# A change to a kernel

A Trainium2 kernel in raw Bass. Each change is traced through the code before it is run; then its result is given, and at the end why.

## The inputs

From the reference program:

~~~python
kernel_name = 'mk_metaformer_d1_conv_nhwc128_r4_95fa12'
_drawn_inputs = setup_inputs
def setup_inputs(seed: int=0):
    np.random.seed(seed)
    _w = jnp.asarray
    def _rec_inputs():
        import jax
        import jax.numpy as jnp
        _gk = jax.random.key(seed)
        x = -0.000125 + 0.9999 * jax.random.normal(jax.random.fold_in(_gk, 1), (16, 32, 32, 32), jnp.float32)
        return x
    x = _rec_inputs()
    def _L0_conv_setup():
        import jax, jax.numpy as jnp
        import numpy as np
        N, C, H, W = (16, 32, 32, 32)
        key = jax.random.key(seed)
        ks = jax.random.split(key, 11)
        u = lambda k, shape: jax.random.uniform(k, shape, jnp.float32, 0.1, 0.9)
        return {'x': jax.random.normal(ks[0], (N, C, H, W), jnp.float32), 'Wq': jax.random.normal(ks[1], (C, C), jnp.float32) / np.float32(np.sqrt(C)), 'Wk': jax.random.normal(ks[2], (C, C), jnp.float32) / np.float32(np.sqrt(C)), 'Wv': jax.random.normal(ks[3], (C, C), jnp.float32) / np.float32(np.sqrt(C)), 'rq': u(ks[4], (C, H, H)), 'rk': u(ks[5], (C, H, H)), 'rv': u(ks[6], (C, H, H)), 'Gq': u(ks[7], (1,)), 'Gk': u(ks[8], (1,)), 'Gv1': u(ks[9], (1,)), 'Gv2': u(ks[10], (1,))}
    _L0_conv_all = _L0_conv_setup()
    _L0_conv_in = {k: v for k, v in _L0_conv_all.items() if k in ('Wq', 'Wk', 'Wv', 'rq', 'rk', 'rv', 'Gq', 'Gk', 'Gv1', 'Gv2')}
    del _L0_conv_all
    def _L0_ffn_setup():
        import jax, jax.numpy as jnp
        import numpy as np
        BN_EPS = 1e-05
        key = jax.random.key(seed)
        k1, k2, k3 = jax.random.split(key, 3)
        B, T, I, H = (16, 512, 32, 32)
        x = jax.random.normal(k1, (B, T, I), dtype=jnp.float32)
        W = jax.random.normal(k2, (H, I), dtype=jnp.float32) * (1.0 / np.sqrt(I))
        V = jnp.linalg.qr(jax.random.normal(k3, (H, H), dtype=jnp.float32))[0]
        gamma = jnp.ones((H,), dtype=jnp.float32)
        beta = jnp.zeros((H,), dtype=jnp.float32)
        return {'x': x, 'W': W, 'V': V, 'gamma': gamma, 'beta': beta}
    _L0_ffn_all = _L0_ffn_setup()
    _L0_ffn_in = {k: v for k, v in _L0_ffn_all.items() if k in ('W', 'V', 'gamma', 'beta')}
    del _L0_ffn_all
    return {'x': x, 'L0_conv_Wq': _L0_conv_in['Wq'], 'L0_conv_Wk': _L0_conv_in['Wk'], 'L0_conv_Wv': _L0_conv_in['Wv'], 'L0_conv_rq': _L0_conv_in['rq'], 'L0_conv_rk': _L0_conv_in['rk'], 'L0_conv_rv': _L0_conv_in['rv'], 'L0_conv_Gq': _L0_conv_in['Gq'], 'L0_conv_Gk': _L0_conv_in['Gk'], 'L0_conv_Gv1': _L0_conv_in['Gv1'], 'L0_conv_Gv2': _L0_conv_in['Gv2'], 'L0_ffn_W': _L0_ffn_in['W'], 'L0_ffn_V': _L0_ffn_in['V'], 'L0_ffn_gamma': _L0_ffn_in['gamma'], 'L0_ffn_beta': _L0_ffn_in['beta']}
def setup_inputs(seed=0):
    import zlib
    import numpy as np
    out = dict(_drawn_inputs(seed))
    spreads = {'L0_ffn_gamma': (1.0, 0.6), 'L0_ffn_beta': (0.0, 0.456)}
    factors = {'L0_conv_rq': 3.801, 'L0_conv_rk': 6.431}
    for name, (base, spread) in spreads.items():
        noise = np.random.default_rng([zlib.crc32(name.encode()), seed]).standard_normal(out[name].shape)
        drawn = base * np.exp(spread * noise) if base else spread * noise
        out[name] = jnp.asarray(drawn.astype(out[name].dtype))
    for name, factor in factors.items():
        out[name] = (out[name] * factor).astype(out[name].dtype)
    return out
~~~

## The kernel

This version passes the check below. Parts that the changes do not touch are left out, as marked.

~~~python
from contextlib import ExitStack
import concourse.bass as bass
from concourse import mybir
P = 128
G = 4
Q = 4
C = 32
COLS = Q * C * C
IMG = C * C
BANK = 512
ROWS = 4
STREAMS = 4
SEG = C // STREAMS
GROUPS = SEG // ROWS
UNITS = 2 * Q
HALF = C // 2
PIECES4 = C // ROWS
CHUNKS = 4
RUN = 2
WARM = 9
ROUNDS = WARM + SEG
SEGMENTS = C * STREAMS
LN_PARTS = [(0, 0, 16), (0, 16, 16), (1, 0, 32), (2, 0, 32), (3, 0, 32)]
ON_DVE = [(0, 3), (1, 1), (1, 3), (2, 1), (2, 3)]
PIECES = [(0, 4), (4, 2), (6, 2)]
STORES = [(0, 0, 4), (2, 4, 4)]
AGREE = 2.0 ** -18
LN1_EPS = 1e-6
LN2_EPS = 1e-5
BN_EPS = 1e-5
ALU = mybir.AluOpType
ACT = mybir.ActivationFunctionType
# ... lines 33 to 35 left out
AX_X = mybir.AxisListType.X
def metaformer_kernel(nc, x, Wq, Wk, Wv, rq, rk, rv, Gq, Gk, Gv1, Gv2, W, V, gamma, beta, out):
# ... lines 38 to 40 left out
    with ExitStack() as ctx:
        def sb(name, shape, dt=F32):
            return ctx.enter_context(nc.sbuf_tensor(name, shape, dt))
        def sem(name):
            return ctx.enter_context(nc.semaphore(name))
# ... lines 46 to 67 left out
        first_sums = att_tile[:, 0:Q * BANK].rearrange("p (q i j) -> p q i j", q=Q, i=HALF)
# ... lines 69 to 71 left out
        wx_q = att_tile[:, :].rearrange("p (i q c) -> p i q c", i=C, q=Q)
# ... lines 73 to 76 left out
        square = sb("square", [P, 2, IMG])
# ... lines 78 to 91 left out
        nought = sb("nought", [P, C])
        ones = sb("ones", [P, 1])
        blank = sb("blank", [P, BANK], BF16)
        bn = sb("bn", [P, UNITS, 6])
        bnv = sb("bnv", [P, 8])
        std, scl, shift = (bnv[:, k:k + 1] for k in range(5, 8))
        from_half = sb("from_half", [P, 2])
# ... lines 99 to 101 left out
        bn_eps = sb("bn_eps", [P, 1])
# ... lines 103 to 107 left out
        ps = ctx.enter_context(nc.psum_tensor("ps", [P, 8, BANK], F32))
# ... lines 109 to 113 left out
        u_product u_half rel_product rel_ready score_a score_b_low score_b_high score_sum score_max score_shifted
        score_exp weight_sum weight_recip weights weights_dve wsum_product early_product early_ready value_product value_ready
        relv_product relv_ready first_sums x2_added x2_ready t_sum t_mean t_centred t_squared t_sum2 t_std t_rstd t_norm
        t_turned wx_product wx_ready bn_part bn_group  bn_mean bn_mean_s bn_off bn_spread
        bn_var bn_std bn_rstd bn_scale bn_shift half_product first_beta first_shift seeded_act
        warm_zero warmed seeded preact state turned_back added_dve added_pool stored
        diff_d diff_sum agreed agree_count flag
        f_marked f_start f_seeded f_preact f_state f_turned""".split()
        S = {n: sem(n) for n in names}
        block = ctx.enter_context(nc.Block())
        def bank(k):
            return ps[:, k, :]
        def group(g):
            return slice(C * g, C * (g + 1))
        SCORE_A, SCORE_B = 2, 0
        SIDE = [6, 7]
        R_BANK = 0
        EARLY_BANKS = [0, 1, 6, 7]
        EARLY = len(EARLY_BANKS)
        WSUM_BANK = [0, 4]
        WX_BANK = [2, 3]
        def wait_y(eng, q):
            if q in (1, 2):
                eng.wait_ge(S["y_ready_pool"], q)
            else:
                eng.wait_ge(S["y_ready_dve"], {0: 2, 3: 3}[q])
        def in_pairs(t):
            return t.rearrange("p (b jp i t) -> p b i jp t", b=2, i=HALF, t=RUN)
        def by_pairs(t):
            return t.rearrange("p i (jp t) -> p i jp t", t=RUN)
        def recip_of(n):
            return soft[:, 1, n // 2, HALF * (n % 2):HALF * (n % 2 + 1)].unsqueeze(2).unsqueeze(3).broadcast_to([P, HALF, C // RUN, RUN])
        def wait_weights(eng, n):
            eng.wait_ge(S["weights_dve" if n % 2 else "weights"], 2 * (n // 2 + 1))
        def unit(t, k):
            return t[:, k % Q, HALF * (k // Q):HALF * (k // Q + 1), :]
        def by_row(t, k):
            return t[:, HALF * (k // Q):HALF * (k // Q + 1), k % Q, :]
        def side_bank(n):
            return bank(SIDE[n % 2])
        def ln_scale(eng, n, done):
            q, row, k = LN_PARTS[n]
            eng.tensor_tensor(y[:, q, row:row + k, :], centred[:, q, row:row + k, :],
                              stat[:, 3, q, row:row + k].unsqueeze(2).broadcast_to([P, k, C]),
                              ALU.mult).then_inc(S[done], 1)
        def round_row(t):
            return (t - WARM) % SEG
        def side(t):
            return ((t - WARM) // SEG) % 2
        def state_out(t, r):
            if t >= WARM:
                return states[:, SEG * r + round_row(t), :, :]
            return warm[:, side(t), r, :, 1:C + 1]
        def state_in(t, r):
            if round_row(t) == 0:
                return start_state(side(t - 1), r)
            return state_out(t - 1, r)
        def start_state(k, r):
            if r == 0:
                return warm[:, k, STREAMS - 1, :, 0:C]
            return warm[:, k, r - 1, :, 1:C + 1]
        def order(t):
            moved = (t - WARM) // SEG - (-WARM) // SEG
            return [(moved + i) % STREAMS for i in range(STREAMS)]
        def count(t, r):
            return STREAMS * t + order(t).index(r) + 1
        STORED = 16 * len(STORES) * STREAMS
        FINAL_SIDE = side(WARM - 1)
        WARM_BANK = 0
        SEEDS = []
# ... lines 184 to 187 left out
        SEED_OF = [None] + [n for n, (t, k) in enumerate(SEEDS) for _ in range(k)]
        def rec_bank(t, r):
            return 2 * r + round_row(t) // ROWS
        def rec_slot(t, r):
            k = round_row(t) % ROWS
            return ps[:, rec_bank(t, r), P * k:P * (k + 1)]
        def seed_place(n, r):
            t, k = SEEDS[n]
            row, at = SEG * r + round_row(t), round_row(t) % ROWS
            return (bank(rec_bank(t, r))[:, P * at:P * (at + k)],
                    wx[:, row:row + k, :].rearrange("p i m -> p (i m)"))
        WARM_BANK = rec_bank(1, order(1)[-1])
        ACT_SEEDED = [(0, order(1)[-1])]
        DVE_SEEDED = [(n, r) for n in range(len(SEEDS)) for r in order(SEEDS[n][0]) if (n, r) not in ACT_SEEDED]
        def wait_seeded(eng, n, r):
            if (n, r) in ACT_SEEDED:
                eng.wait_ge(S["seeded_act"], ACT_SEEDED.index((n, r)) + 1)
            else:
                eng.wait_ge(S["seeded"], DVE_SEEDED.index((n, r)) + 1)
        def added_on_dve(n, r):
            return (n, order(WARM).index(r)) in ON_DVE
        ADDS = [(n, r) for n in range(len(PIECES)) for r in order(WARM)]
        def wait_added(eng, n, r):
            for own in (True, False):
                before = [k for k, a in enumerate([a for a in ADDS if added_on_dve(*a) == own]) if a[1] == r and a[0] <= n]
                if before:
                    eng.wait_ge(S["added_dve"] if own else S["added_pool"], before[-1] + 1)
        @block.sync
        def _(sp):
            def load_x(n):
                q, row, k = LN_PARTS[n]
                sp.dma_start(xin[:, q, row:row + k, :].rearrange("p i j -> p (i j)"),
                             x_dram[q][:, C * row:C * (row + k)]).then_inc(S[f"x_in{n}"], 16)
            def load_small(k, w, done):
                sp.dma_start(wsmall[:, k, :], bass.AP(w.tensor, 0, [[0, G], [C, C], [1, C]])).then_inc(S[done], 16)
            def load_gate(k, gate, done):
                sp.dma_start(gates[:, k:k + 1], bass.AP(gate.tensor, 0, [[0, P], [1, 1]])).then_inc(S[done], 16)
            def spread_y(q):
                sp.wait_ge(S["y_turned_act"], 2 * (q + 1))
                sp.wait_ge(S[f"spread_zero{q}"], 2 if q in (0, 3) else 1)
                for g in range(G):
                    sp.dma_start(spread4[group(g), q, g, :], turned_y[q][group(g), :]).then_inc(S[f"y_in{q}"], 16)
            def spread_att(n):
                wait_weights(sp, n)
                half, gs = n // 2, slice(2 * (n % 2), 2 * (n % 2) + 2)
                sp.wait_ge(S["score_b_high" if half else "score_a"], 1)
                sp.wait_ge(S["rel_product"], PIECES4 // 2 * (half + 1))
                for q in range(Q):
                    sp.dma_start(spread4[group(q), gs, q, BANK * half:BANK * (half + 1)],
                                 rel_tile[group(q), IMG * n:IMG * (n + 1)].rearrange("p (g k) -> p g k", g=2)
                                 ).then_inc(S[f"att_in{half}"], 16)
# ... lines 239 to 277 left out
        def turn_back(row, k, r):
            rows = slice(SEG * r + row, SEG * r + row + k)
            at = P * (SEG * r + row)
            return nc.vector.transpose(back[:, at:at + P * k].rearrange("p (q i j) -> p i q j", q=Q, i=k),
                                       states[:, rows, :, :])
        def add_back(eng, row, k, r):
            rows = slice(SEG * r + row, SEG * r + row + k)
            at = P * (SEG * r + row)
            return eng.tensor_tensor(result[:, :, rows, :], back[:, at:at + P * k].rearrange("p (q i j) -> p q i j", q=Q, i=k),
                                     x2[:, :, rows, :], ALU.add)
        @block.gpsimd
        def _(pool):
# ... lines 290 to 294 left out
            def ln_centre(n):
                q = LN_PARTS[n][0]
                pool.wait_ge(S["ln_sum"], n + 1)
                nc.gpsimd.tensor_scalar(stat[:, 1, q, :], stat[:, 0, q, :], 1.0 / C, None, ALU.mult).then_inc(S["ln_mean"], 1)
                pool.wait_ge(S["ln_mean"], q)
                nc.gpsimd.tensor_tensor(centred[:, q, :, :], xin[:, q, :, :], stat[:, 1, q, :].unsqueeze(2).broadcast_to([P, C, C]),
                                        ALU.subtract).then_inc(S["ln_centred"], 1)
# ... lines 302 to 310 left out
            nc.gpsimd.memset(w_bd[:, :, :], 0.0).then_inc(S["zeros"], 1)
            pool.wait_ge(S["zeros"], 1)
            pool.wait_ge(S["wv_set"], 1)
            for g in range(G):
                nc.gpsimd.tensor_copy(w_bd[group(g), :, group(g)], wturned[group(g), :, :]).then_inc(S["w_set"], 1)
            pool.wait_ge(S["w_set"], G)
            nc.gpsimd.memset(average[:, :, :], 0.0).then_inc(S["zeros"], 1)
            nc.gpsimd.memset(ln2_eps[:, :], LN2_EPS).then_inc(S["eps2_set"], 1)
            nc.gpsimd.memset(bn_eps[:, :], BN_EPS).then_inc(S["bn_eps_set"], 1)
            nc.gpsimd.memset(ones[:, :], 1.0).then_inc(S["ones_set"], 1)
            nc.gpsimd.memset(blank[:, :], 0.0).then_inc(S["blank_set"], 1)
            nc.gpsimd.memset(warm[:, :, :, :, :], 0.0).then_inc(S["warm_zero"], 1)
            pool.wait_ge(S["zeros"], 2)
            for k in range(1 - G, G):
                nc.gpsimd.affine_select(out=average[:, :, :], in_=average[:, :, :], compare_op=ALU.not_equal,
                                        fill=1.0 / G, base=C * k, pattern=[[-C, G], [-1, C]],
                                        channel_multiplier=1).then_inc(S["average_set"], 1)
                pool.wait_ge(S["average_set"], k + G)
            def shift_scores(n):
                pool.wait_ge(S["score_max"], n + 1)
                nc.gpsimd.tensor_tensor(att_m[:, n, :, :], att_m[:, n, :, :],
                                        soft[:, 0, n, :].unsqueeze(2).broadcast_to([P, C, C]),
                                        ALU.subtract).then_inc(S["score_shifted"], 1)
            def weigh(n):
                pool.wait_ge(S["weight_recip"], n + 1)
                for g in range(2):
                    nc.gpsimd.tensor_tensor(turned_att[:, n, g, :, :, :], by_pairs(att[:, n, g, :, :]), recip_of(2 * n + g), ALU.mult
                                            ).then_inc(S["weights"], 1)
# ... lines 339 to 342 left out
            shift_scores(3)
            weigh(2)
            def sums_add(k):
                pool.wait_ge(S["first_sums"], k + 1)
                nc.gpsimd.tensor_tensor(unit(x2, k), first_sums[:, k, :, :], unit(x2, k), ALU.add).then_inc(S["x2_added"], 1)
            def centre(k):
                pool.wait_ge(S["t_sum"], k + 1)
                nc.gpsimd.tensor_scalar(stat2[:, 1, k, :], stat2[:, 0, k, :], 1.0 / C, None, ALU.mult).then_inc(S["t_mean"], 1)
                pool.wait_ge(S["t_mean"], k + 1)
                nc.gpsimd.tensor_tensor(unit(x2n, k), unit(x2, k), stat2[:, 1, k, :].unsqueeze(2).broadcast_to([P, HALF, C]),
                                        ALU.subtract).then_inc(S["t_centred"], 1)
            def scale(k):
                pool.wait_ge(S["t_rstd"], k + 1)
                pool.wait_ge(S["t_squared"], k + 1)
                nc.gpsimd.tensor_tensor(unit(x2n, k), unit(x2n, k), stat2[:, 3, k, :].unsqueeze(2).broadcast_to([P, HALF, C]),
                                        ALU.mult).then_inc(S["t_norm"], 1)
            sums_add(0)
            sums_add(1)
            sums_add(2)
            centre(0)
            sums_add(3)
            centre(1)
            centre(2)
            scale(0)
            centre(3)
            scale(1)
            scale(2)
            centre(4)
            scale(3)
            centre(5)
            centre(6)
            scale(4)
            centre(7)
            scale(5)
            scale(6)
            scale(7)
            for n, r in ADDS:
                if not added_on_dve(n, r):
                    pool.wait_ge(S["turned_back"], ADDS.index((n, r)) + 1)
                    add_back(nc.gpsimd, *PIECES[n], r).then_inc(S["added_pool"], 1)
        @block.scalar
        def _(act):
# ... lines 385 to 400 left out
            def ln_std(n):
                q, row, k = LN_PARTS[n]
                act.wait_ge(S["ln_sum2"], n + 1)
                act.wait_ge(S["eps1_set"], 1)
                nc.scalar.activation(stat[:, 3, q, row:row + k], stat[:, 2, q, row:row + k], ACT.Sqrt,
                                     bias=ln1_eps[:, :], scale=1.0 / C).then_inc(S["ln_std"], 1)
            def spread_out(k, at):
                act.wait_ge(S["gates_in"], 32)
                act.wait_ge(S["wqk_in"], 32)
                nc.scalar.activation(spread[group(k), :].rearrange("p (g c) -> p g c", g=G),
                                     wsmall[group(k), at, :].unsqueeze(1).broadcast_to([C, G, C]), ACT.Identity,
                                     scale=gates[group(k), k:k + 1]).then_inc(S["w_spread"], 1)
            def u_half(q, k):
                act.wait_ge(S["u_product"], 2 * q + k + 1)
                nc.scalar.copy(u_tile[:, IMG * q + BANK * k:IMG * q + BANK * (k + 1)], bank(SIDE[k])).then_inc(S["u_half"], 1)
            def rel_out(n):
                rows = slice(ROWS * (n % 4), ROWS * (n % 4 + 1))
                act.wait_ge(S["rel_product"], n + 1)
                nc.scalar.copy(rel[:, n // 4, :, rows, :], side_bank(n).rearrange("p (i g j) -> p g i j", i=ROWS, g=G)
                               ).then_inc(S["rel_ready"], 1)
            def score_exp(n):
                act.wait_ge(S["score_shifted"], n + 1)
                nc.scalar.activation(att_tile[:, IMG * n:IMG * (n + 1)], att_tile[:, IMG * n:IMG * (n + 1)], ACT.Exp
                                     ).then_inc(S["score_exp"], 1)
            def value_out(n):
                act.wait_ge(S["value_product"], n - EARLY + 1)
                nc.scalar.copy(v_tile[:, BANK * n:BANK * (n + 1)], bank(n)).then_inc(S["value_ready"], 1)
            def turn_y(q):
                wait_y(act, q)
                if q == 2:
                    act.wait_ge(S["r_product"], 1)
                if q == 3:
                    act.wait_ge(S["y_in0"], 16 * G)
                for b in range(2):
                    nc.scalar.copy(in_pairs(turned_y[q])[:, b], by_pairs(y[:, q, HALF * b:HALF * (b + 1), :])).then_inc(S["y_turned_act"], 1)
# ... lines 436 to 485 left out
            nc.scalar.preload_act_table(ACT.Sqrt)
            def sums_out(k):
                act.wait_ge(S["wsum_product"], 1)
                act.wait_ge(S["relv_ready"], 4)
                nc.scalar.copy(first_sums[:, k, :, :], ps[:, 0:4, :].rearrange("p b (j q i) -> p q i (b j)", q=Q, i=HALF)[:, k]
                               ).then_inc(S["first_sums"], 1)
            def t_square(k):
                act.wait_ge(S["t_centred"], k + 1)
                if k >= 2:
                    act.wait_ge(S["t_sum2"], k - 1)
                nc.scalar.activation(square[:, k % 2, 0:BANK].rearrange("p (i j) -> p i j", j=C),
                                     unit(x2n, k), ACT.Square).then_inc(S["t_squared"], 1)
            def t_std(k):
                act.wait_ge(S["t_sum2"], k + 1)
                act.wait_ge(S["eps2_set"], 1)
                nc.scalar.activation(stat2[:, 3, k, :], stat2[:, 2, k, :], ACT.Sqrt,
                                     bias=ln2_eps[:, :], scale=1.0 / C).then_inc(S["t_std"], 1)
            def wx_out(k):
                act.wait_ge(S["wx_product"], k + 1)
                if k >= UNITS - 2:
                    act.wait_ge(S["bn_part"], k + 1)
                nc.scalar.copy(by_row(wx_q, k), bank(WX_BANK[k % 2]).rearrange("p (i c) -> p i c", c=C)).then_inc(S["wx_ready"], 1)
            sums_out(0)
            sums_out(1)
            sums_out(2)
            sums_out(3)
            t_square(0)
            t_std(0)
            t_square(1)
            t_square(2)
            t_std(1)
            t_std(2)
            t_square(3)
            t_std(3)
            wx_out(0)
            t_square(4)
            t_std(4)
            t_square(5)
            t_square(6)
            wx_out(1)
            t_std(5)
            t_square(7)
            wx_out(2)
            t_std(6)
            wx_out(3)
            t_std(7)
            wx_out(4)
            wx_out(5)
            wx_out(6)
            wx_out(7)
            act.wait_ge(S["bn_var"], 1)
            act.wait_ge(S["bn_eps_set"], 1)
            nc.scalar.activation(std, ps[:, 7, 1:2], ACT.Sqrt, bias=bn_eps[:, :]).then_inc(S["bn_std"], 1)
            nc.scalar.activation(table_load[:, :], bn_eps[:, :], ACT.Sigmoid)
            act.wait_ge(S["bn_shift"], 1)
            def act_seeds(n):
                for m, r in ACT_SEEDED:
                    if m == n:
                        if rec_bank(SEEDS[n][0], r) == WARM_BANK:
                            act.wait_ge(S["warmed"], 1)
                        out, rows = seed_place(n, r)
                        nc.scalar.activation(out, rows, ACT.Identity, bias=shift, scale=scl
                                             ).then_inc(S["seeded_act"], 1)
# ... lines 549 to 572 left out
        def _(dve):
            nc.vector.memset(spread4[:, 0, 0:2, :], 0.0).then_inc(S["spread_zero0"], 1)
            def ln_sum(n):
                q, row, k = LN_PARTS[n]
                rows = slice(row, row + k)
                dve.wait_ge(S[f"x_in{n}"], 16)
                nc.vector.tensor_reduce(stat[:, 0, q, rows], xin[:, q, rows, :], AX_X, ALU.add).then_inc(S["ln_sum"], 1)
            def ln_centre(n):
                q, row, k = LN_PARTS[n]
                rows = slice(row, row + k)
                dve.wait_ge(S["ln_sum"], n + 1)
                nc.vector.scalar_tensor_tensor(out=centred[:, q, rows, :],
                                               in0=stat[:, 0, q, rows].unsqueeze(2).broadcast_to([P, k, C]), scalar=-1.0 / C,
                                               in1=xin[:, q, rows, :], op0=ALU.mult, op1=ALU.add).then_inc(S["ln_centred_dve"], 1)
            def ln_sum2(n):
                q, row, k = LN_PARTS[n]
                dve.wait_ge(S["ln_squared"], n + 1)
                nc.vector.tensor_reduce(stat[:, 2, q, row:row + k],
                                        square[:, n % 2, 0:C * k].rearrange("p (i j) -> p i j", j=C),
                                        AX_X, ALU.add).then_inc(S["ln_sum2"], 1)
            def ln_rstd(n):
                q, row, k = LN_PARTS[n]
                dve.wait_ge(S["ln_std"], n + 1)
                nc.vector.reciprocal(stat[:, 3, q, row:row + k], stat[:, 3, q, row:row + k]).then_inc(S["ln_rstd"], 1)
            def ln_out(n):
                dve.wait_ge(S["ln_rstd"], n + 1)
                ln_scale(nc.vector, n, "y_ready_dve")
# ... lines 600 to 622 left out
            def early_out(n):
                dve.wait_ge(S["early_product"], n + 1)
                nc.vector.tensor_copy(v_tile[:, BANK * n:BANK * (n + 1)], bank(EARLY_BANKS[n])).then_inc(S["early_ready"], 1)
# ... lines 626 to 641 left out
            def score_max(n):
                dve.wait_ge(S["score_sum"], n + 1)
                nc.vector.tensor_reduce(soft[:, 0, n, :], att_m[:, n, :, :], AX_X, ALU.max).then_inc(S["score_max"], 1)
            def weight_sum(n):
                dve.wait_ge(S["score_exp"], n + 1)
                nc.vector.tensor_reduce(soft[:, 1, n, :], att_m[:, n, :, :], AX_X, ALU.add).then_inc(S["weight_sum"], 1)
                dve.wait_ge(S["weight_sum"], n + 1)
                nc.vector.reciprocal(soft[:, 1, n, :], soft[:, 1, n, :]).then_inc(S["weight_recip"], 1)
            def relv_out(n):
                rows = slice(ROWS * n, ROWS * (n + 1))
                dve.wait_ge(S["relv_product"], n + 1)
                nc.vector.tensor_tensor(x2[:, :, rows, :], bank(4 + n % 4).rearrange("p (i q j) -> p q i j", i=ROWS, q=Q),
                                        xin[:, :, rows, :], ALU.add).then_inc(S["relv_ready"], 1)
            def weigh(n):
                dve.wait_ge(S["weight_recip"], n + 1)
                for g in range(2):
                    nc.vector.tensor_tensor(turned_att[:, n, g, :, :, :], by_pairs(att[:, n, g, :, :]), recip_of(2 * n + g), ALU.mult
                                            ).then_inc(S["weights_dve"], 1)
# ... lines 660 to 673 left out
            for n in range(PIECES4 // 2):
                relv_out(n)
            def residual(k):
                q = k % Q
                dve.wait_ge(S["relv_ready"], PIECES4)
                dve.wait_ge(S["wsum_product"], 2)
                first = WSUM_BANK[1]
                nc.vector.tensor_tensor(unit(x2, k),
                                        ps[:, first:first + 4, :].rearrange("p b (j q i) -> p q i (b j)", q=Q, i=HALF)[:, q],
                                        unit(x2, k), ALU.add).then_inc(S["x2_ready"], 1)
            def t_sum(k):
                if k < Q:
                    dve.wait_ge(S["x2_added"], k + 1)
                else:
                    dve.wait_ge(S["x2_ready"], k + 1 - Q)
                nc.vector.tensor_reduce(stat2[:, 0, k, :], unit(x2, k), AX_X, ALU.add).then_inc(S["t_sum"], 1)
            def t_sum2(k):
                dve.wait_ge(S["t_squared"], k + 1)
                nc.vector.tensor_reduce(stat2[:, 2, k, :], square[:, k % 2, 0:BANK].rearrange("p (m j) -> p m j", j=C),
                                        AX_X, ALU.add).then_inc(S["t_sum2"], 1)
            def t_rstd(k):
                dve.wait_ge(S["t_std"], k + 1)
                nc.vector.reciprocal(stat2[:, 3, k, :], stat2[:, 3, k, :]).then_inc(S["t_rstd"], 1)
            def t_turn(k):
                dve.wait_ge(S["t_norm"], k + 1)
                nc.vector.transpose(by_row(tokens, k), unit(x2n, k)).then_inc(S["t_turned"], 1)
            def bn_part(k):
                if k < UNITS - 2:
                    dve.wait_ge(S["wx_ready"], k + 1)
                    nc.vector.bn_stats(bn[:, k, :], by_row(wx_q, k)).then_inc(S["bn_part"], 1)
                else:
                    dve.wait_ge(S["wx_product"], k + 1)
                    nc.vector.bn_stats(bn[:, k, :], bank(WX_BANK[k % 2])).then_inc(S["bn_part"], 1)
            relv_out(4)
            relv_out(5)
            t_sum(0)
            relv_out(6)
            t_sum(1)
            relv_out(7)
            t_sum(2)
            t_sum2(0)
            t_sum(3)
            t_rstd(0)
            t_sum2(1)
            t_turn(0)
            t_sum2(2)
            t_rstd(1)
            residual(4)
            t_rstd(2)
            t_sum(4)
            t_sum2(3)
            residual(5)
            t_rstd(3)
            t_sum(5)
            t_turn(1)
            residual(6)
            t_sum2(4)
            t_sum(6)
            residual(7)
            t_rstd(4)
            t_sum(7)
            t_turn(2)
            t_sum2(5)
            t_turn(3)
            t_turn(4)
            t_rstd(5)
            t_sum2(6)
            bn_part(0)
            t_sum2(7)
            bn_part(1)
            t_rstd(6)
            bn_part(2)
            t_rstd(7)
            t_turn(5)
            bn_part(3)
            t_turn(6)
            bn_part(4)
            t_turn(7)
            bn_part(5)
            bn_part(6)
            bn_part(7)
            gmean, gvar, off, spr, negmean = (bnv[:, k:k + 1] for k in range(5))
            dve.wait_ge(S["bn_part"], UNITS)
            nc.vector.bn_aggr(bnv[:, 0:2], bn[:, :, :]).then_inc(S["bn_group"], 1)
            dve.wait_ge(S["bn_mean"], 1)
            nc.vector.tensor_tensor(off, gmean, ps[:, 7, 0:1], ALU.subtract).then_inc(S["bn_off"], 1)
            nc.vector.tensor_scalar(negmean, ps[:, 7, 0:1], -1.0, None, ALU.mult).then_inc(S["bn_mean_s"], 1)
            dve.wait_ge(S["bn_off"], 1)
            nc.vector.scalar_tensor_tensor(out=spr, in0=off, scalar=off, in1=gvar, op0=ALU.mult,
                                           op1=ALU.add).then_inc(S["bn_spread"], 1)
            dve.wait_ge(S["bn_std"], 1)
            dve.wait_ge(S["affine_in"], 32)
            nc.vector.reciprocal(std, std).then_inc(S["bn_rstd"], 1)
            dve.wait_ge(S["bn_rstd"], 1)
            nc.vector.tensor_tensor(scl, std, affine[:, 0:1], ALU.mult).then_inc(S["bn_scale"], 1)
            dve.wait_ge(S["bn_scale"], 1)
            dve.wait_ge(S["bn_mean_s"], 1)
            dve.wait_ge(S["first_beta"], 1)
            nc.vector.scalar_tensor_tensor(out=first_shift, in0=scl, scalar=negmean, in1=first_beta, op0=ALU.mult,
                                           op1=ALU.add).then_inc(S["first_shift"], 1)
            nc.vector.scalar_tensor_tensor(out=shift, in0=scl, scalar=negmean, in1=affine[:, 1:2], op0=ALU.mult,
                                           op1=ALU.add).then_inc(S["bn_shift"], 1)
            dve.wait_ge(S["bn_shift"], 1)
            def seed(n, r):
                out, rows = seed_place(n, r)
                return nc.vector.tensor_scalar(out, rows, scl, shift, ALU.mult, ALU.add)
            def seeds(n):
                for r in [r for m, r in DVE_SEEDED if m == n]:
                    if n == 0 and rec_bank(1, r) == WARM_BANK:
                        dve.wait_ge(S["warmed"], 1)
                    if n >= 2:
                        dve.wait_ge(S["state"], count(SEEDS[n - 1][0] - 1, r))
                    seed(n, r).then_inc(S["seeded"], 1)
# ... lines 787 to 813 left out
            with dve.If(repeat == 1):
                PASS = SEG * STREAMS
# ... lines 816 to 831 left out
        def _(pe):
# ... lines 833 to 837 left out
            def keep_warm(k, n):
                for _ in range(n):
                    ins = nc.tensor.matmul(bank(k), xin[:, 0, 0:4, :].rearrange("p i j -> p (i j)"),
                                           xin[:, 0, 0:16, :].rearrange("p i j -> p (i j)"),
                                           start=True, stop=True)
                return ins
            def relative_factor():
                pe.wait_ge(S["w_spread"], 2)
                pe.wait_ge(S["r_in_s"], 16 * 2)
                for k in range(2):
                    ins = nc.tensor.matmul(bank(R_BANK + k), spread[:, :], r_in[:, BANK * k:BANK * (k + 1)],
                                           start=True, stop=True)
                ins.then_inc(S["r_product"], 1)
# ... lines 851 to 861 left out
            def score(half, j, q):
                first = SCORE_B if half else SCORE_A
                at = G * HALF * (j % 8)
                return nc.tensor.matmul(ps[group(q), first + j // 8, at:at + G * HALF].rearrange("p (g i) -> p g i", g=G),
                                        u[:, q, :, j], y_bd[:, q, :, half, j // RUN, :, j % RUN],
                                        start=True, stop=True)
            def scores(half, js):
                for j in js:
                    for q in range(Q):
                        ins = score(half, j, q)
                return ins
# ... lines 873 to 881 left out
            def project_values(n, at, done):
                for k in range(ROWS):
                    j = ROWS * n + k
                    for q in range(Q):
                        ins = nc.tensor.matmul(bank(at)[group(q), P * k:P * (k + 1)], y[:, q, :, j],
                                               w_bd[:, 0, :], start=True, stop=True)
                ins.then_inc(S[done], 1)
# ... lines 889 to 900 left out
            def weighted_sums(half):
                first = WSUM_BANK[half]
                for j in range(C):
                    if half and j % 8 == 0:
                        pe.wait_ge(S["relv_ready"], 5 + j // 8)
                    at = Q * HALF * (j % 8)
                    for g in range(G):
                        ins = nc.tensor.matmul(ps[group(g), first + j // 8, at:at + Q * HALF].rearrange("p (q i) -> p q i", q=Q),
                                               v_t[:, j, g, :], att_bd[:, g, :, half, j // RUN, :, j % RUN],
                                               start=True, stop=True)
                ins.then_inc(S["wsum_product"], 1)
            def project_wx(k):
                pe.wait_ge(S["t_turned"], k + 1)
                if k < 2:
                    pe.wait_ge(S["x2_added"], Q)
                else:
                    pe.wait_ge(S["wx_ready"], k - 1)
                nc.tensor.matmul(bank(WX_BANK[k % 2]), w_bd[:, 1, :], by_row(tokens, k),
                                 start=True, stop=True).then_inc(S["wx_product"], 1)
            pe.wait_ge(S["x_in0"], 16)
            keep_warm(2, 4)
# ... lines 922 to 960 left out
            weighted_sums(1)
            def blank_banks(ks):
                for k in ks:
                    ins = nc.tensor.matmul(bank(k), blank[:, 0:P], blank[:, :], start=True, stop=True)
                return ins
            pe.wait_ge(S["blank_set"], 1)
            pe.wait_ge(S["x2_added"], Q)
            blank_banks([0, 1] + [WARM_BANK] * 8)
            project_wx(0)
            blank_banks([WARM_BANK] * 4)
            project_wx(1)
            pe.wait_ge(S["x2_ready"], Q)
            blank_banks([4, 5, 6, 7] + [WARM_BANK] * 6)
            project_wx(2)
            blank_banks([WARM_BANK] * 2)
# ... lines 976 to 980 left out
            blank_banks([WARM_BANK] * 6)
            pe.wait_ge(S["bn_group"], 1)
            avg = average[:, :, :].rearrange("p g c -> p (g c)")
            nc.tensor.matmul(ps[:, 7, 0:1], avg, bnv[:, 0:1], start=False, stop=True,
                             skip_group_check=True).then_inc(S["bn_mean"], 1)
            blank_banks([WARM_BANK] * 2)
            pe.wait_ge(S["bn_spread"], 1)
            nc.tensor.matmul(ps[:, 7, 1:2], avg, bnv[:, 3:4], start=False, stop=True,
                             skip_group_check=True).then_inc(S["bn_var"], 1)
            blank_banks([WARM_BANK] * 8).then_inc(S["warmed"], 1)
            for t in range(1, ROUNDS):
                for r in order(t):
# ... lines 993 to 996 left out
                    nc.tensor.matmul(rec_slot(t, r), w_bd[:, 2, :], state_in(t, r), start=False, stop=True,
                                     skip_group_check=True).then_inc(S["preact"], 1)
            pe.wait_ge(S["agreed"], 1)
            nc.tensor.matmul(ps[0:1, 0, 0:1], agreed[:, :], ones[:, :], start=True, stop=True).then_inc(S["agree_count"], 1)
            pe.wait_ge(S["flag"], 1)
            repeat = pe.value_load(repeat_flag[0:1, 0:1], min_val=0, max_val=1)
# ... lines 1003 to 1016 left out
_INS = ["x", "L0_conv_Wq", "L0_conv_Wk", "L0_conv_Wv", "L0_conv_rq", "L0_conv_rk", "L0_conv_rv", "L0_conv_Gq",
        "L0_conv_Gk", "L0_conv_Gv1", "L0_conv_Gv2", "L0_ffn_W", "L0_ffn_V", "L0_ffn_gamma", "L0_ffn_beta"]
_OUTS = [((16, 32, 32, 32), "float32")]
def kernel(**inputs):
# ... lines 1021 to 1026 left out
    for name in _INS:
        a = _np.ascontiguousarray(inputs[name])
        arrays[f"in_{name}_dram"] = a
        args.append(nc.dram_tensor(f"in_{name}_dram", a.shape, _mybir.dt.from_np(a.dtype), kind="ExternalInput").ap())
    for i, (shape, dtype) in enumerate(_OUTS):
        dt = _mybir.dt.from_np(_np.dtype(dtype))
        args.append(nc.dram_tensor(f"out_{i}_dram", shape, dt, kind="ExternalOutput").ap())
# ... lines 1034 to 1038 left out
~~~

## The check

Each version is built for the chip and then run in the instruction-level simulator with its race detector on. The run must end, and the outputs must be finite and agree with the reference within bounds. A version can fail by a data race, a semaphore race, a deadlock, NaN or inf, wrong values, a read of memory that it has not written, or a refusal by the build. The simulator fills memory that was never written with NaN and refuses most reads of bytes that still belong to an earlier tile.

## Change 1, to the kernel above

~~~diff
--- before.py
+++ after.py
@@ -92,7 +92,15 @@
         nought = sb("nought", [P, C])
         ones = sb("ones", [P, 1])
         blank = sb("blank", [P, BANK], BF16)
-        bn = sb("bn", [P, UNITS, 6])
+        bn = sb("bn", [P, UNITS - Q, 6])
+        sums = sb("sums", [P, 2, Q])
+        folded = sb("folded", [P, 2, 2])
+        folded2 = sb("folded2", [P, 2])
+        pivot = sb("pivot", [P, 3])
+        negpivot, off_first, off_first_sq = (pivot[:, n:n + 1] for n in range(3))
+        halves = sb("halves", [P, 2, 2])
+        off = sb("off", [P, 2])
+        off_sq = sb("off_sq", [P, 2])
         bnv = sb("bnv", [P, 8])
         std, scl, shift = (bnv[:, k:k + 1] for k in range(5, 8))
         from_half = sb("from_half", [P, 2])
@@ -114,7 +122,7 @@
         u_product u_half rel_product rel_ready score_a score_b_low score_b_high score_sum score_max score_shifted
         score_exp weight_sum weight_recip weights weights_dve wsum_product early_product early_ready value_product value_ready
         relv_product relv_ready first_sums x2_added x2_ready t_sum t_mean t_centred t_squared t_sum2 t_std t_rstd t_norm
-        t_turned wx_product wx_ready bn_part bn_group  bn_mean bn_mean_s bn_off bn_spread
+        t_turned wx_product wx_ready bn_pivot wx_squared bn_folded bn_folded2 bn_off_first bn_off_sq bn_first bn_part bn_group  bn_mean bn_mean_s bn_off bn_spread
         bn_var bn_std bn_rstd bn_scale bn_shift half_product first_beta first_shift seeded_act
         warm_zero warmed seeded preact state turned_back added_dve added_pool stored
         diff_d diff_sum agreed agree_count flag
@@ -131,6 +139,8 @@
         EARLY_BANKS = [0, 1, 6, 7]
         EARLY = len(EARLY_BANKS)
         WSUM_BANK = [0, 4]
+        SUMS_POOL = [2, 3]
+        SUMS_DVE = [k for k in range(UNITS) if k not in SUMS_POOL]
         WX_BANK = [2, 3]
         def wait_y(eng, q):
             if q in (1, 2):
@@ -149,6 +159,11 @@
             return t[:, k % Q, HALF * (k // Q):HALF * (k // Q + 1), :]
         def by_row(t, k):
             return t[:, HALF * (k // Q):HALF * (k // Q + 1), k % Q, :]
+        def wait_x2(eng, k):
+            if k in SUMS_POOL:
+                eng.wait_ge(S["x2_added"], SUMS_POOL.index(k) + 1)
+            else:
+                eng.wait_ge(S["x2_ready"], SUMS_DVE.index(k) + 1)
         def side_bank(n):
             return bank(SIDE[n % 2])
         def ln_scale(eng, n, done):
@@ -323,7 +338,7 @@
             pool.wait_ge(S["zeros"], 2)
             for k in range(1 - G, G):
                 nc.gpsimd.affine_select(out=average[:, :, :], in_=average[:, :, :], compare_op=ALU.not_equal,
-                                        fill=1.0 / G, base=C * k, pattern=[[-C, G], [-1, C]],
+                                        fill=0.5 / G, base=C * k, pattern=[[-C, G], [-1, C]],
                                         channel_multiplier=1).then_inc(S["average_set"], 1)
                 pool.wait_ge(S["average_set"], k + G)
             def shift_scores(n):
@@ -343,7 +358,7 @@
             shift_scores(3)
             weigh(2)
             def sums_add(k):
-                pool.wait_ge(S["first_sums"], k + 1)
+                pool.wait_ge(S["first_sums"], SUMS_POOL.index(k) + 1)
                 nc.gpsimd.tensor_tensor(unit(x2, k), first_sums[:, k, :, :], unit(x2, k), ALU.add).then_inc(S["x2_added"], 1)
             def centre(k):
                 pool.wait_ge(S["t_sum"], k + 1)
@@ -356,26 +371,37 @@
                 pool.wait_ge(S["t_squared"], k + 1)
                 nc.gpsimd.tensor_tensor(unit(x2n, k), unit(x2n, k), stat2[:, 3, k, :].unsqueeze(2).broadcast_to([P, HALF, C]),
                                         ALU.mult).then_inc(S["t_norm"], 1)
-            sums_add(0)
-            sums_add(1)
             sums_add(2)
             centre(0)
             sums_add(3)
             centre(1)
             centre(2)
+            centre(3)
             scale(0)
-            centre(3)
             scale(1)
             scale(2)
+            scale(3)
             centre(4)
-            scale(3)
             centre(5)
             centre(6)
+            centre(7)
             scale(4)
-            centre(7)
             scale(5)
             scale(6)
             scale(7)
+            pool.wait_ge(S["wx_squared"], Q)
+            pool.wait_ge(S["bn_pivot"], 1)
+            nc.gpsimd.tensor_tensor(folded[:, :, :], sums[:, :, 0:2], sums[:, :, 2:4], ALU.add).then_inc(S["bn_folded"], 1)
+            pool.wait_ge(S["bn_folded"], 1)
+            nc.gpsimd.tensor_tensor(folded2[:, :], folded[:, :, 0], folded[:, :, 1], ALU.add).then_inc(S["bn_folded2"], 1)
+            pool.wait_ge(S["bn_folded2"], 1)
+            nc.gpsimd.tensor_scalar(off_first, folded2[:, 0:1], 1.0 / (Q * BANK), negpivot, ALU.mult, ALU.add).then_inc(S["bn_off_first"], 1)
+            nc.gpsimd.tensor_scalar(halves[:, 0, 0:1], folded2[:, 0:1], 1.0 / (Q * BANK), None, ALU.mult).then_inc(S["bn_first"], 1)
+            pool.wait_ge(S["bn_off_first"], 1)
+            nc.gpsimd.tensor_tensor(off_first_sq, off_first, off_first, ALU.mult).then_inc(S["bn_off_sq"], 1)
+            pool.wait_ge(S["bn_off_sq"], 1)
+            nc.gpsimd.tensor_scalar(halves[:, 0, 1:2], folded2[:, 1:2], 1.0 / (Q * BANK), off_first_sq, ALU.mult, ALU.subtract
+                                    ).then_inc(S["bn_first"], 1)
             for n, r in ADDS:
                 if not added_on_dve(n, r):
                     pool.wait_ge(S["turned_back"], ADDS.index((n, r)) + 1)
@@ -503,10 +529,19 @@
             def wx_out(k):
                 act.wait_ge(S["wx_product"], k + 1)
                 if k >= UNITS - 2:
-                    act.wait_ge(S["bn_part"], k + 1)
-                nc.scalar.copy(by_row(wx_q, k), bank(WX_BANK[k % 2]).rearrange("p (i c) -> p i c", c=C)).then_inc(S["wx_ready"], 1)
-            sums_out(0)
-            sums_out(1)
+                    act.wait_ge(S["bn_part"], k + 1 - Q)
+                if k < Q:
+                    nc.scalar.activation(by_row(wx_q, k), bank(WX_BANK[k % 2]).rearrange("p (i c) -> p i c", c=C), ACT.Copy,
+                                         accum_out=sums[:, 0, k:k + 1]).then_inc(S["wx_ready"], 1)
+                else:
+                    nc.scalar.copy(by_row(wx_q, k), bank(WX_BANK[k % 2]).rearrange("p (i c) -> p i c", c=C)
+                                   ).then_inc(S["wx_ready"], 1)
+            def bn_square(k):
+                act.wait_ge(S["bn_pivot"], 1)
+                if k >= 2:
+                    act.wait_ge(S["wx_squared"], k - 1)
+                nc.scalar.activation(square[:, k % 2, BANK:2 * BANK].rearrange("p (i c) -> p i c", c=C), by_row(wx_q, k),
+                                     ACT.Square, bias=negpivot, accum_out=sums[:, 1, k:k + 1]).then_inc(S["wx_squared"], 1)
             sums_out(2)
             sums_out(3)
             t_square(0)
@@ -514,28 +549,32 @@
             t_square(1)
             t_square(2)
             t_std(1)
+            t_square(3)
             t_std(2)
-            t_square(3)
             t_std(3)
             wx_out(0)
             t_square(4)
+            wx_out(1)
+            t_square(5)
             t_std(4)
-            t_square(5)
             t_square(6)
-            wx_out(1)
+            bn_square(0)
             t_std(5)
             t_square(7)
             wx_out(2)
+            bn_square(1)
             t_std(6)
             wx_out(3)
+            bn_square(2)
             t_std(7)
             wx_out(4)
+            bn_square(3)
             wx_out(5)
             wx_out(6)
             wx_out(7)
             act.wait_ge(S["bn_var"], 1)
             act.wait_ge(S["bn_eps_set"], 1)
-            nc.scalar.activation(std, ps[:, 7, 1:2], ACT.Sqrt, bias=bn_eps[:, :]).then_inc(S["bn_std"], 1)
+            nc.scalar.activation(std, ps[:, 6, 0:1], ACT.Sqrt, bias=bn_eps[:, :]).then_inc(S["bn_std"], 1)
             nc.scalar.activation(table_load[:, :], bn_eps[:, :], ACT.Sigmoid)
             act.wait_ge(S["bn_shift"], 1)
             def act_seeds(n):
@@ -674,18 +713,15 @@
             for n in range(PIECES4 // 2):
                 relv_out(n)
             def residual(k):
-                q = k % Q
-                dve.wait_ge(S["relv_ready"], PIECES4)
-                dve.wait_ge(S["wsum_product"], 2)
-                first = WSUM_BANK[1]
+                half, q = k // Q, k % Q
+                dve.wait_ge(S["relv_ready"], 4 * (half + 1))
+                dve.wait_ge(S["wsum_product"], half + 1)
+                first = WSUM_BANK[half]
                 nc.vector.tensor_tensor(unit(x2, k),
                                         ps[:, first:first + 4, :].rearrange("p b (j q i) -> p q i (b j)", q=Q, i=HALF)[:, q],
                                         unit(x2, k), ALU.add).then_inc(S["x2_ready"], 1)
             def t_sum(k):
-                if k < Q:
-                    dve.wait_ge(S["x2_added"], k + 1)
-                else:
-                    dve.wait_ge(S["x2_ready"], k + 1 - Q)
+                wait_x2(dve, k)
                 nc.vector.tensor_reduce(stat2[:, 0, k, :], unit(x2, k), AX_X, ALU.add).then_inc(S["t_sum"], 1)
             def t_sum2(k):
                 dve.wait_ge(S["t_squared"], k + 1)
@@ -697,70 +733,71 @@
             def t_turn(k):
                 dve.wait_ge(S["t_norm"], k + 1)
                 nc.vector.transpose(by_row(tokens, k), unit(x2n, k)).then_inc(S["t_turned"], 1)
+            def neg_mean(k):
+                dve.wait_ge(S["wx_ready"], k + 1)
+                nc.vector.tensor_scalar(negpivot, sums[:, 0, k:k + 1], -1.0 / BANK, None, ALU.mult).then_inc(S["bn_pivot"], 1)
             def bn_part(k):
                 if k < UNITS - 2:
                     dve.wait_ge(S["wx_ready"], k + 1)
-                    nc.vector.bn_stats(bn[:, k, :], by_row(wx_q, k)).then_inc(S["bn_part"], 1)
+                    nc.vector.bn_stats(bn[:, k - Q, :], by_row(wx_q, k)).then_inc(S["bn_part"], 1)
                 else:
                     dve.wait_ge(S["wx_product"], k + 1)
-                    nc.vector.bn_stats(bn[:, k, :], bank(WX_BANK[k % 2])).then_inc(S["bn_part"], 1)
+                    nc.vector.bn_stats(bn[:, k - Q, :], bank(WX_BANK[k % 2])).then_inc(S["bn_part"], 1)
+            residual(0)
+            t_sum(0)
+            residual(1)
             relv_out(4)
+            t_sum(1)
             relv_out(5)
-            t_sum(0)
-            relv_out(6)
-            t_sum(1)
-            relv_out(7)
             t_sum(2)
             t_sum2(0)
+            relv_out(6)
             t_sum(3)
+            relv_out(7)
+            t_sum2(1)
             t_rstd(0)
-            t_sum2(1)
-            t_turn(0)
             t_sum2(2)
             t_rstd(1)
+            t_sum2(3)
+            t_turn(0)
+            t_rstd(2)
+            t_turn(1)
             residual(4)
-            t_rstd(2)
+            t_rstd(3)
+            residual(5)
             t_sum(4)
-            t_sum2(3)
-            residual(5)
-            t_rstd(3)
+            residual(6)
             t_sum(5)
-            t_turn(1)
-            residual(6)
+            residual(7)
+            t_sum(6)
             t_sum2(4)
-            t_sum(6)
-            residual(7)
+            t_sum(7)
             t_rstd(4)
-            t_sum(7)
+            neg_mean(0)
             t_turn(2)
             t_sum2(5)
             t_turn(3)
+            t_sum2(6)
             t_turn(4)
             t_rstd(5)
-            t_sum2(6)
-            bn_part(0)
+            t_rstd(6)
             t_sum2(7)
-            bn_part(1)
-            t_rstd(6)
-            bn_part(2)
+            t_turn(5)
             t_rstd(7)
-            t_turn(5)
-            bn_part(3)
             t_turn(6)
             bn_part(4)
             t_turn(7)
             bn_part(5)
             bn_part(6)
             bn_part(7)
-            gmean, gvar, off, spr, negmean = (bnv[:, k:k + 1] for k in range(5))
-            dve.wait_ge(S["bn_part"], UNITS)
-            nc.vector.bn_aggr(bnv[:, 0:2], bn[:, :, :]).then_inc(S["bn_group"], 1)
+            negmean = bnv[:, 4:5]
+            dve.wait_ge(S["bn_part"], UNITS - Q)
+            nc.vector.bn_aggr(halves[:, 1, :], bn[:, :, :]).then_inc(S["bn_group"], 1)
             dve.wait_ge(S["bn_mean"], 1)
-            nc.vector.tensor_tensor(off, gmean, ps[:, 7, 0:1], ALU.subtract).then_inc(S["bn_off"], 1)
+            nc.vector.tensor_tensor(off[:, :], halves[:, :, 0], ps[:, 7, 0:1].broadcast_to([P, 2]), ALU.subtract).then_inc(S["bn_off"], 1)
             nc.vector.tensor_scalar(negmean, ps[:, 7, 0:1], -1.0, None, ALU.mult).then_inc(S["bn_mean_s"], 1)
             dve.wait_ge(S["bn_off"], 1)
-            nc.vector.scalar_tensor_tensor(out=spr, in0=off, scalar=off, in1=gvar, op0=ALU.mult,
-                                           op1=ALU.add).then_inc(S["bn_spread"], 1)
+            nc.vector.tensor_tensor(off_sq[:, :], off[:, :], off[:, :], ALU.mult).then_inc(S["bn_spread"], 1)
             dve.wait_ge(S["bn_std"], 1)
             dve.wait_ge(S["affine_in"], 32)
             nc.vector.reciprocal(std, std).then_inc(S["bn_rstd"], 1)
@@ -912,7 +949,7 @@
             def project_wx(k):
                 pe.wait_ge(S["t_turned"], k + 1)
                 if k < 2:
-                    pe.wait_ge(S["x2_added"], Q)
+                    wait_x2(pe, Q - 1)
                 else:
                     pe.wait_ge(S["wx_ready"], k - 1)
                 nc.tensor.matmul(bank(WX_BANK[k % 2]), w_bd[:, 1, :], by_row(tokens, k),
@@ -964,12 +1001,13 @@
                     ins = nc.tensor.matmul(bank(k), blank[:, 0:P], blank[:, :], start=True, stop=True)
                 return ins
             pe.wait_ge(S["blank_set"], 1)
-            pe.wait_ge(S["x2_added"], Q)
+            for n in range(Q):
+                wait_x2(pe, n)
             blank_banks([0, 1] + [WARM_BANK] * 8)
             project_wx(0)
             blank_banks([WARM_BANK] * 4)
             project_wx(1)
-            pe.wait_ge(S["x2_ready"], Q)
+            wait_x2(pe, UNITS - 1)
             blank_banks([4, 5, 6, 7] + [WARM_BANK] * 6)
             project_wx(2)
             blank_banks([WARM_BANK] * 2)
@@ -981,12 +1019,17 @@
             blank_banks([WARM_BANK] * 6)
             pe.wait_ge(S["bn_group"], 1)
             avg = average[:, :, :].rearrange("p g c -> p (g c)")
-            nc.tensor.matmul(ps[:, 7, 0:1], avg, bnv[:, 0:1], start=False, stop=True,
-                             skip_group_check=True).then_inc(S["bn_mean"], 1)
-            blank_banks([WARM_BANK] * 2)
+            pe.wait_ge(S["bn_first"], 2)
+            for h in range(2):
+                ins = nc.tensor.matmul(ps[:, 7, 0:1], avg, halves[:, h, 0:1], start=False, stop=True, skip_group_check=True)
+            ins.then_inc(S["bn_mean"], 1)
+            for h in range(2):
+                nc.tensor.matmul(ps[:, 6, 0:1], avg, halves[:, h, 1:2], start=False, stop=True, skip_group_check=True)
+            blank_banks([WARM_BANK])
             pe.wait_ge(S["bn_spread"], 1)
-            nc.tensor.matmul(ps[:, 7, 1:2], avg, bnv[:, 3:4], start=False, stop=True,
-                             skip_group_check=True).then_inc(S["bn_var"], 1)
+            for h in range(2):
+                ins = nc.tensor.matmul(ps[:, 6, 0:1], avg, off_sq[:, h:h + 1], start=False, stop=True, skip_group_check=True)
+            ins.then_inc(S["bn_var"], 1)
             blank_banks([WARM_BANK] * 8).then_inc(S["warmed"], 1)
             for t in range(1, ROUNDS):
                 for r in order(t):
~~~

### Trace

1. Hunks in order.
 - SBUF: `bn` shrinks to 4 units; `sums`, `folded`, `folded2`, `pivot`, `halves`, `off`, `off_sq` are added, each of at most 32 bytes per partition.
 - New semaphores: `bn_pivot`, `wx_squared`, `bn_folded`, `bn_folded2`, `bn_off_first`, `bn_off_sq`, `bn_first`.
 - `SUMS_POOL = [2, 3]`, `SUMS_DVE = [0, 1, 4, 5, 6, 7]`, and the helper `wait_x2`.
 - `average` is filled with 0.5/G.
 - Pool: only `sums_add(2)` and `sums_add(3)` remain; centre/scale are reordered; a fold chain follows.
 - ACT: `sums_out(2)` and `sums_out(3)` only; `wx_out` with `accum_out` for k<4; `bn_square(0..3)`; the variance is read from bank 6.
 - DVE: `residual(0)` and `residual(1)` read banks 0 to 3; reordering; `neg_mean`; `bn_part(4..7)` only; two-column `off` and `off_sq`.
 - PE: waits through `wait_x2`; mean in bank 7, variance in bank 6, two matmuls per sum.

2. Counts of `wait_x2`. k=0,1 give `x2_ready` 1,2; k=2,3 give `x2_added` 1,2; k=4..7 give `x2_ready` 3..6. DVE issues residual 0,1,4,5,6,7 in that order, so counts match. Pool waits `first_sums` at `SUMS_POOL.index(k) + 1` = 1,2 and ACT issues `sums_out(2)`, `sums_out(3)`. These agree.

3. Do PE writes to banks 0 to 3 wait for all readers? PE waits `x2_ready`>=2 and `x2_added`>=2 before `blank_banks([0, 1] ...)`. `x2_added`=2 implies `first_sums`=2, hence the ACT reads ended. Closed by the `for n in range(Q): wait_x2(pe, n)` loop. The same waits protect `first_sums` in `att_tile` from `wx_out(0)`.

4. Readers of banks 0 to 3 against each other. `residual(0)` on DVE waits `relv_ready`>=4 and `wsum_product`>=1, then reads `ps[:, 0:4, :]`. `sums_out(2)` on ACT waits `wsum_product`>=1 and `relv_ready`>=4, then reads `ps[:, 0:4, :]`. Is there an edge between them? None: the two streams are released by the same pair of counts. `residual(1)` and `sums_out(3)` likewise have no edge. Before the change DVE read only banks 4 to 7 at this stage and ACT alone read 0 to 3.
 The Trainium skill's PSUM page says ScalarE read with VectorE read on one bank and quadrant raises a collision, reads against reads included, even at disjoint columns. Each reads all 128 partitions and strides through all four banks (8 j values per bank), so the footprints meet in every bank. The kernel itself orders such a pair elsewhere: `wx_out(k)` for k>=6 waits `bn_part` although `bn_stats` on that bank is only a read. Here nothing takes that role. This is a finding of an unordered PSUM bank conflict.

5. Same-engine reads on ACT. `bn_square(k)` reads `by_row(wx_q, k)`, written by `wx_out(k)` on ACT. Its waits are `bn_pivot`>=1, and for k>=2 `wx_squared`>=k-1.
 - k=0: `bn_pivot` follows DVE's wait on `wx_ready`>=1. Covered.
 - k=1: `t_std(5)` earlier waits `t_sum2`>=6, which needs `t_squared`>=6 from `t_square(5)`, issued after `wx_out(1)` on the strict FIFO. Covered through that increment, if ACT completes in order.
 - k=2: the order is `wx_out(2)`, `bn_square(1)`, `t_std(6)`, `wx_out(3)`, `bn_square(2)`. `t_std(6)` needs `t_sum2`>=7, from `t_square(6)`, older than `wx_out(2)`. `wx_out(3)` needs `wx_product`>=4, whose PE wait is `wx_ready`>=2, not 3. `wx_squared`>=1 is `bn_square(0)`, older as well. No wait shows that `wx_out(2)` has completed.
 - k=3: `wx_out(4)` needs `wx_product`>=5, hence `wx_ready`>=3; `wx_ready` 4 is not covered. `wx_squared`>=2 is `bn_square(1)`, older than `wx_out(3)`.
 The skill describes a same-engine read after write on DVE and ACT as unsafe without a semaphore, in a measured adjacent case. Here other instructions intervene, and the skill notes that on DVE one intervening op removed the stale read, so the chip may read right. For a checker that goes by semaphores, the read stays unordered. The code elsewhere waits on its own engine, as `dve.wait_ge(S["bn_scale"], 1)` shows. A second race finding.

6. Does `square` collide? `t_square` uses columns 0 to 511, `bn_square` 512 to 1023 of IMG=1024. Rewrites of slot k%2 wait `wx_squared`>=k-1. Disjoint and ordered.

7. Fold chain. Pool waits `wx_squared`>=4; `wx_out(3)` precedes `bn_square(3)`, so all eight `sums` are written. Each link has its own wait: `bn_folded`, `bn_folded2`, `bn_off_first`, `bn_off_sq`. `halves[:, 0, 0:1]` and `[:, 0, 1:2]` give `bn_first`=2, and PE waits for 2. Pool operands are all SBUF. Legal.

8. Values. `sums[:, 0, k]` covers 512 elements; four give 2048 = `Q * BANK`. Variance of the first half is mean((x+negpivot)^2) minus (mean+negpivot)^2, correct. The average uses 0.5/4 over two halves and four groups: total weight 1. Variance is the weighted sum of half variances plus squared offsets. Correct.

9. Banks 6 and 7. `blank_banks([4, 5, 6, 7] ...)` leaves zeros with bits set, so `start=False` adds onto 0. PE writes bank 6 while DVE reads bank 7: different banks. The final pair into bank 6 waits `bn_spread`; ACT reads after `bn_var`. `WARM_BANK` is bank 0, since `order(1)` is [1,2,3,0]. Lines 976 to 980 (remaining products) are unseen, so their columns are not judged.

10. Deadlock check of the new order. `t_sum2(0)` before `relv_out(6)`: it needs `centre(0)` after `sums_add(2)`, which needs `wsum_product` 1 only. Fine. `t_rstd(4)` needs `t_std(4)` behind `wx_out(1)`, which needs `t_turned` 2, already issued. `t_sum2(6)` needs `centre(6)`, with `t_sum` 7 done. `t_rstd(6)` needs `wx_out(2)` and `t_turned` 3, done. `t_rstd(7)` sits behind `wx_out(3)` and `t_turned` 4, done. `bn_part(4)` needs `t_turned` 5, done. `wx_out(6)` waits `bn_part`>=3, which is the bank read of unit 6. No cycle.

11. Ranking. The pair `residual(0)`/`sums_out(2)` is met first, is released by identical counts, and reads the same four PSUM banks from two engines. The unguarded reads of `bn_square(2)` and `bn_square(3)` come later and are of the same class. The arithmetic and progress hold. The forecast is a race report, the bank conflict first; the remaining doubt is whether the checker counts read against read and same-engine ACT order.

Verdict before the run: it fails with a data race (chance of passing: 23 in 100).

### Result

The version failed with a data race.

~~~text
PsumBankConflict: PSUM bank conflict (core 0): Activation READ(ps) and the earlier DVE READ(ps) both use PSUM bank 0, partitions 0-31, and nothing orders them: the earlier instruction is DVE instruction #53 and engine Activation is only synchronized with DVE instructions through #52.
Prior Instruction I-925 : DVE TensorTensor wait:S[wsum_product]>=1 out=[dt.float32@u_tile_set:[[4096, 128], [1, 512]]] in=[dt.float32@ps_set:[[4096, 128], [1, 16], [64, 32]], dt.float32@u_tile_set:[[4096, 128], [1, 512]]] op=AluOpType.add  update:S[x2_ready]++1
Current Instruction I-445 : ACT TensorCopy wait:S[relv_ready]>=4 out=[dt.float32@att_tile_set+1024:[[4096, 128], [1, 512]]] in=[dt.float32@ps_set+32:[[4096, 128], [1, 16], [64, 32]]]  update:S[first_sums]++1
~~~

## Trying a fix

Step 4 found the reported fault: `residual(0)` (I-925, DVE #53, `wsum_product`>=1) and a `sums_out` (I-445, `relv_ready`>=4) read bank 0 unordered, because Activation knows DVE only through #52. Waiting in `sums_out` for `x2_ready`>=2 covers both residuals. Step 5's missing `wx_ready` waits in `bn_square` are mended too.

~~~diff
--- before.py
+++ after.py
@@ -512,4 +512,5 @@
             nc.scalar.preload_act_table(ACT.Sqrt)
             def sums_out(k):
+                act.wait_ge(S["x2_ready"], len([n for n in SUMS_DVE if n < Q]))
                 act.wait_ge(S["wsum_product"], 1)
                 act.wait_ge(S["relv_ready"], 4)
@@ -538,4 +539,5 @@
                                    ).then_inc(S["wx_ready"], 1)
             def bn_square(k):
+                act.wait_ge(S["wx_ready"], k + 1)
                 act.wait_ge(S["bn_pivot"], 1)
                 if k >= 2:
~~~

`SUMS_DVE` holds two units below `Q`, so ACT reads banks 0 to 3 only after `residual(0)` and `residual(1)`. Neither residual waits for `sums_out`, and DVE needs `x2_added` first at `t_sum(2)`, so no cycle arises. Every `wx_out(k)` is issued before its `bn_square(k)`, so that wait can be met. The main remaining risk is the earlier `t_sum(0)`: it may release `centre(0)` before users of memory that an unprinted line shares with `x2n`. Chance of passing: 77 in 100.

The patched version passed the check.

The run confirms that the patched version passes; it was not run on a chip. The patch cures the fault: `x2_ready`>=2 puts both `sums_out` reads after both residual reads. It gives up the overlap of those ACT and DVE reads of banks 0 to 3, and ACT also waits through `t_sum(0)`. The `wx_ready` waits in `bn_square` were not tested alone, so the need for them is not proven. The risk named for `x2n` was a guess at left-out lines.

## Why change 1 failed

The rule is in the message and in the Trainium skill's PSUM page: two engines on one bank and quadrant collide, reads against reads included. Before the change ACT alone read banks 0 to 3 at this stage, so its place in one queue kept these reads apart.

A chip would be harmed if the reads overlap, which identical release counts make likely: the skill reports the error status and wrong data for ScalarE-read with VectorE-read. Not run on a chip.

The trace in hindsight. The forecast was right, and step 4 decided it. One detail of step 10 is too narrow: `sums_add(2)` needs more than `wsum_product` 1, since `sums_out(2)` also waits `relv_ready`>=4; DVE issues those four earlier, so its conclusion stands. In the patched version it needs both residuals as well, which DVE issues before `t_sum2(0)`. The result settles the doubt whether read against read counts. It does not settle step 5's second race, `bn_square(2)` and `bn_square(3)` reading `wx_q`: the first report came before it, and the patched version adds `act.wait_ge(S["wx_ready"], k + 1)` there, so no run shows the check's answer to that gap alone. Step 9 left the products in lines 976 to 980 unjudged; step 10's cycle check assumed they follow the printed pattern.

To carry over. When work on a PSUM bank is split between ScalarE and VectorE, check that a wait orders even their reads of each bank and quadrant; waiting on the same producer counts orders neither against the other.
